# Rescheduling the routing goals, the FFN weight maximum and some filler work around the start of the expert pipeline

A Trainium2 kernel in raw Bass, reviewed for correctness before it was run.

## The reference

~~~python
import numpy as np
import jax
import jax.numpy as jnp
def _softmax(x, axis=-1):
    return jax.nn.softmax(x, axis=axis)
def _gelu(x):
    return jax.nn.gelu(x, approximate=True)
def _silu(x):
    return jax.nn.silu(x)
def _sigmoid(x):
    return jax.nn.sigmoid(x)
def _layernorm(x, axis=-1, eps=1e-05):
    m = jnp.mean(x, axis=axis, keepdims=True)
    v = jnp.var(x, axis=axis, keepdims=True)
    return (x - m) / jnp.sqrt(v + eps)
def _scatter_add(tgt, idx, src, axis=0):
    return tgt.at[idx].add(src)
def _segment_sum(src, seg, n):
    return jax.ops.segment_sum(src, seg, n)
kernel_name = 'mk_flamingo_gated_d2_seqx_r4_74d05b'
def setup_inputs(seed: int=0):
    np.random.seed(seed)
    _w = jnp.asarray
    def _rec_inputs():
        import jax
        import jax.numpy as jnp
        _rk = jax.random.key(seed)
        x = -0.0003929 + 0.9999 * jax.random.normal(jax.random.fold_in(_rk, 1), (8, 256, 256), jnp.float32)
        _lenS = 256 - jax.random.randint(jax.random.fold_in(_rk, 7), (8,), 0, max(1, 256 // 4) + 1, jnp.int32)
        _lenS2 = 120 - jax.random.randint(jax.random.fold_in(_rk, 8), (8,), 0, max(1, 120 // 4) + 1, jnp.int32)
        _ctx_512P = jax.random.normal(jax.random.fold_in(_rk, 11), (8, 16, 128), jnp.float32)
        _ctx_512c = jax.random.dirichlet(jax.random.fold_in(_rk, 511), 0.3 * jnp.ones((16,), jnp.float32), (8, 120))
        _ctx_512t = jnp.einsum('bsk,bkd->bsd', _ctx_512c, _ctx_512P)
        _ctx_512t = _ctx_512t * jax.lax.rsqrt(jnp.mean(jnp.square(_ctx_512t)) + 1e-12) * 0.953939
        ctx_512 = 4.13588e-05 + 0.999923 * (_ctx_512t + 0.3 * jax.random.normal(jax.random.fold_in(_rk, 611), (8, 120, 128), jnp.float32))
        _g = jax.random.normal(jax.random.fold_in(_rk, 9001), (2, 2), jnp.float32)
        _g = jnp.sign(_g) * jnp.maximum(jnp.abs(_g), 1.0) + (_g == 0) * 1.0
        g_xattn = _g[0]
        g_ffn = _g[1]
        return (x, ctx_512, g_xattn, g_ffn)
    x, ctx_512, g_xattn, g_ffn = _rec_inputs()
    def _L0_xattn_setup():
        import jax, jax.numpy as jnp
        import numpy as np
        B, LQ, LK = (8, 512, 512)
        QD, KD, VD = (256, 128, 128)
        key = jax.random.key(seed)
        ks = jax.random.split(key, 9)
        s = 0.02
        return {'query': jax.random.normal(ks[0], (B, LQ, QD), jnp.float32), 'key': jax.random.normal(ks[1], (B, LK, KD), jnp.float32), 'value': jax.random.normal(ks[2], (B, LK, VD), jnp.float32), 'Wq': jax.random.normal(ks[3], (QD, QD), jnp.float32) * s, 'bq': jnp.zeros((QD,), jnp.float32), 'Wk': jax.random.normal(ks[4], (KD, QD), jnp.float32) * s, 'bk': jnp.zeros((QD,), jnp.float32), 'Wv': jax.random.normal(ks[5], (VD, QD), jnp.float32) * s, 'bv': jnp.zeros((QD,), jnp.float32)}
    _L0_xattn_all = _L0_xattn_setup()
    _L0_xattn_in = {k: v for k, v in _L0_xattn_all.items() if k in ('Wq', 'bq', 'Wk', 'bk', 'Wv', 'bv')}
    del _L0_xattn_all
    def _L0_ffn_setup():
        import jax, jax.numpy as jnp
        import numpy as np
        B, S, D = (2, 512, 256)
        DFF = 512
        E_FFN = 8
        E_ZERO = 4
        E_TOT = E_FFN + E_ZERO
        TOP_K = 2
        key = jax.random.key(seed)
        k1, k2, k3, k4 = jax.random.split(key, 4)
        x = jax.random.normal(k1, (B, S, D), dtype=jnp.float32)
        gate_w = jax.random.normal(k2, (E_TOT, D), dtype=jnp.float32) * (1.0 / np.sqrt(D))
        expert_bias = jnp.zeros((E_TOT,), dtype=jnp.float32)
        w1 = jax.random.normal(k3, (E_FFN, DFF, D), dtype=jnp.float32) * (1.0 / np.sqrt(D))
        w2 = jax.random.normal(k4, (E_FFN, D, DFF), dtype=jnp.float32) * (1.0 / np.sqrt(DFF))
        return {'x': x, 'gate_w': gate_w, 'expert_bias': expert_bias, 'w1': w1, 'w2': w2}
    _L0_ffn_all = _L0_ffn_setup()
    _L0_ffn_in = {k: v for k, v in _L0_ffn_all.items() if k in ('gate_w', 'expert_bias', 'w1', 'w2')}
    del _L0_ffn_all
    def _L1_xattn_setup():
        import jax, jax.numpy as jnp
        import numpy as np
        HEADS = 16
        D_MODEL = 256
        IMG_MODEL = 128
        D_K = D_MODEL // HEADS
        key = jax.random.key(seed)
        ks = jax.random.split(key, 12)
        B, LQ, LKV = (8, 512, 256)
        s_dm = 1.0 / np.sqrt(D_MODEL)
        s_im = 1.0 / np.sqrt(IMG_MODEL)
        return {'q': jax.random.normal(ks[0], (B, LQ, D_MODEL), jnp.float32), 'k': jax.random.normal(ks[1], (B, LKV, IMG_MODEL), jnp.float32), 'v': jax.random.normal(ks[2], (B, LKV, IMG_MODEL), jnp.float32), 'Wq': jax.random.normal(ks[3], (D_MODEL, D_MODEL), jnp.float32) * s_dm, 'bq': jnp.zeros((D_MODEL,), jnp.float32), 'Wk': jax.random.normal(ks[4], (IMG_MODEL, D_MODEL), jnp.float32) * s_im, 'bk': jnp.zeros((D_MODEL,), jnp.float32), 'Wv': jax.random.normal(ks[5], (IMG_MODEL, D_MODEL), jnp.float32) * s_im, 'bv': jnp.zeros((D_MODEL,), jnp.float32), 'Wo': jax.random.normal(ks[6], (D_MODEL, D_MODEL), jnp.float32) * s_dm, 'bo': jnp.zeros((D_MODEL,), jnp.float32)}
    _L1_xattn_all = _L1_xattn_setup()
    _L1_xattn_in = {k: v for k, v in _L1_xattn_all.items() if k in ('Wq', 'bq', 'Wk', 'bk', 'Wv', 'bv', 'Wo', 'bo')}
    del _L1_xattn_all
    def _L1_ffn_setup():
        import jax, jax.numpy as jnp
        import numpy as np
        FP8_MAX = 448.0
        def quant_fp8(x):
            amax = jnp.max(jnp.abs(x)).astype(jnp.float32)
            scale = jnp.minimum(FP8_MAX / jnp.maximum(amax, 1e-12), FP8_MAX)
            x_fp8 = jnp.clip(x * scale, -FP8_MAX, FP8_MAX).astype(jnp.float8_e4m3fn)
            return (x_fp8, 1.0 / scale)
        key = jax.random.key(seed)
        k1, k2, k3 = jax.random.split(key, 3)
        B, S, IN, OUT = (4, 2048, 256, 256)
        input = jax.random.normal(k1, (B, S, IN), dtype=jnp.float32)
        bound = 1.0 / np.sqrt(IN)
        weight = jax.random.uniform(k2, (OUT, IN), dtype=jnp.float32, minval=-bound, maxval=bound)
        bias = jax.random.uniform(k3, (OUT,), dtype=jnp.float32, minval=-bound, maxval=bound)
        return {'input': input, 'weight': weight, 'bias': bias}
    _L1_ffn_all = _L1_ffn_setup()
    _L1_ffn_in = {k: v for k, v in _L1_ffn_all.items() if k in ('weight', 'bias')}
    del _L1_ffn_all
    return {'x': x, 'ctx_512': ctx_512, 'g_xattn': g_xattn, 'g_ffn': g_ffn, 'L0_xattn_Wq': _L0_xattn_in['Wq'], 'L0_xattn_bq': _L0_xattn_in['bq'], 'L0_xattn_Wk': _L0_xattn_in['Wk'], 'L0_xattn_bk': _L0_xattn_in['bk'], 'L0_xattn_Wv': _L0_xattn_in['Wv'], 'L0_xattn_bv': _L0_xattn_in['bv'], 'L0_ffn_gate_w': _L0_ffn_in['gate_w'], 'L0_ffn_expert_bias': _L0_ffn_in['expert_bias'], 'L0_ffn_w1': _L0_ffn_in['w1'], 'L0_ffn_w2': _L0_ffn_in['w2'], 'L1_xattn_Wq': _L1_xattn_in['Wq'], 'L1_xattn_bq': _L1_xattn_in['bq'], 'L1_xattn_Wk': _L1_xattn_in['Wk'], 'L1_xattn_bk': _L1_xattn_in['bk'], 'L1_xattn_Wv': _L1_xattn_in['Wv'], 'L1_xattn_bv': _L1_xattn_in['bv'], 'L1_xattn_Wo': _L1_xattn_in['Wo'], 'L1_xattn_bo': _L1_xattn_in['bo'], 'L1_ffn_weight': _L1_ffn_in['weight'], 'L1_ffn_bias': _L1_ffn_in['bias']}
def reference(x, ctx_512, g_xattn, g_ffn, L0_xattn_Wq, L0_xattn_bq, L0_xattn_Wk, L0_xattn_bk, L0_xattn_Wv, L0_xattn_bv, L0_ffn_gate_w, L0_ffn_expert_bias, L0_ffn_w1, L0_ffn_w2, L1_xattn_Wq, L1_xattn_bq, L1_xattn_Wk, L1_xattn_bk, L1_xattn_Wv, L1_xattn_bv, L1_xattn_Wo, L1_xattn_bo, L1_ffn_weight, L1_ffn_bias):
    import jax
    import jax.numpy as jnp
    def _L0_xattn_ref(query, key, value, Wq, bq, Wk, bk, Wv, bv):
        import jax, jax.numpy as jnp
        import numpy as np
        B, LQ, LK = (8, 512, 512)
        QD, KD, VD = (256, 128, 128)
        q = jnp.einsum('bld,de->ble', query, Wq) + bq
        k = jnp.einsum('bld,de->ble', key, Wk) + bk
        v = jnp.einsum('bld,de->ble', value, Wv) + bv
        scores = jnp.einsum('bqe,bke->bqk', q, k)
        attn = jax.nn.softmax(scores, axis=-1)
        out = jnp.einsum('bqk,bke->bqe', attn, v)
        return out
    def _L0_ffn_ref(x, gate_w, expert_bias, w1, w2):
        import jax, jax.numpy as jnp
        import numpy as np
        B, S, D = (2, 512, 256)
        DFF = 512
        E_FFN = 8
        E_ZERO = 4
        E_TOT = E_FFN + E_ZERO
        TOP_K = 2
        logits = jnp.einsum('btd,ed->bte', x, gate_w) + expert_bias
        topk_logits, topk_idx = jax.lax.top_k(logits, TOP_K)
        topk_w = jax.nn.softmax(topk_logits, axis=-1)
        onehot = jax.nn.one_hot(topk_idx, E_TOT, dtype=x.dtype)
        w = jnp.einsum('btk,btke->bte', topk_w, onehot)
        w_ffn = w[..., :E_FFN]
        w_zero = jnp.sum(w[..., E_FFN:], axis=-1)
        h = jax.nn.silu(jnp.einsum('btd,efd->btef', x, w1))
        y = jnp.einsum('btef,edf->bted', h, w2)
        out = jnp.einsum('bte,bted->btd', w_ffn, y) + w_zero[..., None] * x
        return out
    def _L1_xattn_ref(q, k, v, Wq, bq, Wk, bk, Wv, bv, Wo, bo):
        import jax, jax.numpy as jnp
        import numpy as np
        HEADS = 16
        D_MODEL = 256
        IMG_MODEL = 128
        D_K = D_MODEL // HEADS
        B, LQ, _ = q.shape
        LKV = k.shape[1]
        qh = (q @ Wq + bq).reshape(B, LQ, HEADS, D_K).transpose(0, 2, 1, 3)
        kh = (k @ Wk + bk).reshape(B, LKV, HEADS, D_K).transpose(0, 2, 1, 3)
        vh = (v @ Wv + bv).reshape(B, LKV, HEADS, D_K).transpose(0, 2, 1, 3)
        scale = 1.0 / np.sqrt(D_K)
        scores = jnp.einsum('bhqd,bhkd->bhqk', qh, kh) * scale
        attn = jax.nn.softmax(scores, axis=-1)
        out = jnp.einsum('bhqk,bhkd->bhqd', attn, vh)
        concat = out.transpose(0, 2, 1, 3).reshape(B, LQ, D_MODEL)
        return concat @ Wo + bo
    def _L1_ffn_ref(input, weight, bias):
        import jax, jax.numpy as jnp
        import numpy as np
        FP8_MAX = 448.0
        def quant_fp8(x):
            amax = jnp.max(jnp.abs(x)).astype(jnp.float32)
            scale = jnp.minimum(FP8_MAX / jnp.maximum(amax, 1e-12), FP8_MAX)
            x_fp8 = jnp.clip(x * scale, -FP8_MAX, FP8_MAX).astype(jnp.float8_e4m3fn)
            return (x_fp8, 1.0 / scale)
        prev_shape = input.shape
        x2d = input.reshape(-1, weight.shape[1])
        w_fp8, w_scale = quant_fp8(weight)
        x_fp8, x_scale = quant_fp8(x2d)
        acc = jnp.matmul(x_fp8.astype(jnp.float32), w_fp8.astype(jnp.float32).T)
        out2d = (acc * (x_scale * w_scale) + bias).astype(jnp.bfloat16)
        out = out2d.reshape(*prev_shape[:-1], weight.shape[0]).astype(input.dtype)
        return out
    x = x + jnp.tanh(g_xattn[0]) * _L0_xattn_ref(_layernorm(x, axis=-1), ctx_512, ctx_512, L0_xattn_Wq, L0_xattn_bq, L0_xattn_Wk, L0_xattn_bk, L0_xattn_Wv, L0_xattn_bv)
    x = x + jnp.tanh(g_ffn[0]) * _L0_ffn_ref(_layernorm(x, axis=-1), L0_ffn_gate_w, L0_ffn_expert_bias, L0_ffn_w1, L0_ffn_w2)
    x = x + jnp.tanh(g_xattn[1]) * _L1_xattn_ref(_layernorm(x, axis=-1), ctx_512, ctx_512, L1_xattn_Wq, L1_xattn_bq, L1_xattn_Wk, L1_xattn_bk, L1_xattn_Wv, L1_xattn_bv, L1_xattn_Wo, L1_xattn_bo)
    x = x + jnp.tanh(g_ffn[1]) * _L1_ffn_ref(_layernorm(x, axis=-1), L1_ffn_weight, L1_ffn_bias)
    return x
_drawn_inputs = setup_inputs
def setup_inputs(seed=0):
    import zlib
    import numpy as np
    out = dict(_drawn_inputs(seed))
    spreads = {'g_ffn': (-1.0, 0.2),
     'L0_xattn_bq': (0.0, 0.1),
     'L0_xattn_bk': (0.0, 0.8),
     'L0_xattn_bv': (0.0, 0.1),
     'L0_ffn_expert_bias': (0.0, 0.1),
     'L1_xattn_bq': (0.0, 0.315),
     'L1_xattn_bk': (0.0, 0.8),
     'L1_xattn_bv': (0.0, 0.1),
     'L1_xattn_bo': (0.0, 0.1)}
    factors = {}
    for name, (base, spread) in spreads.items():
        noise = np.random.default_rng([zlib.crc32(name.encode()), seed]).standard_normal(out[name].shape)
        drawn = base * np.exp(spread * noise) if base else spread * noise
        out[name] = jnp.asarray(drawn.astype(out[name].dtype))
    for name, factor in factors.items():
        out[name] = (out[name] * factor).astype(out[name].dtype)
    return out
~~~

## The kernel before

This version passed the check below.

Parts that the change does not touch are left out, as marked.

~~~python
import itertools
from contextlib import ExitStack
import concourse.bass as bass
import numpy as np
from concourse import mybir
ALU = mybir.AluOpType
ACT = mybir.ActivationFunctionType
AX = mybir.AxisListType.X
F32, F32R, BF16, F16, I32 = (mybir.dt.float32, mybir.dt.float32r, mybir.dt.bfloat16, mybir.dt.float16,
                             mybir.dt.int32)
P = 128
B, S, D = 8, 256, 256
LK = 120
U = S // P
TILES = B * U
XP = D + 2
KP = LK + 12
VP = D + 12
C = D // P
E_ALL, E_FFN, FF = 12, 8, 512
FC = FF // P
WE = C * FF + FC * D
CHUNK = 512
CHUNKS = E_FFN * WE // CHUNK
LOADS = 8
PER_LOAD = CHUNKS // LOADS
BLOCKS = 2 * TILES + E_FFN - 1
PAIRS = (BLOCKS + 1) // 2
Y_ROWS, ZEROS = 1 + 2 * TILES * P + 2 * P, 4 * CHUNK
HEADS, DK = 16, 16
NB = 4
HG = HEADS // NB
EPS = 1e-5
GATES = 32
FP8_MAX = 448.0
EXPONENT, HALF_BIT, LEAST = 0x7F800000, 0x00400000, 1.5 * 2.0 ** 14
BLOCK_UP, HALF_BLOCK = 1.5 * 2.0 ** 23 * P, (P - 1) / 2
class Chain:
    def __init__(self, eng, sem, tick):
        self.eng, self.sem, self.tick, self.n, self.seen = eng, sem, tick, 0, 0
    def mark(self, ins):
        ins.then_inc(self.sem, 1)
        self.n = self.n + 1
# ... lines 44 to 57 left out
def build(nc, x, ctxT, wq0T, wk0, wv0, bq0, bk0, bv0, gateT, gbias, wmoe, wq1, wk1, wv1, wo1,
          bq1, bk1, bv1, bo1, wfT, bf, gains, c_ident, c_tri, c_count, c_token, c_head, out):
    ctx = ExitStack()
    with ctx:
        HB = B // 2 * LK
        def sb(name, shape, dt=F32, stack=ctx):
            return stack.enter_context(nc.sbuf_tensor(name, shape, dt))
        def sem(name):
            return ctx.enter_context(nc.semaphore(name))
        two = [ctx.enter_context(nc.psum_tensor(f"two{i}", [P, 1024], F32)) for i in range(4)]
        bank = [two[i // 2][:, i % 2 * 512:i % 2 * 512 + 512] for i in range(8)]
        xn_d = nc.dram_tensor("xn_d", [1 + B * S, XP], F32).ap()
        y_d = nc.dram_tensor("y_d", [Y_ROWS, D], F32).ap()
# ... lines 71 to 116 left out
        XT = E_FFN * WE - ZEROS - B * C * S
# ... lines 118 to 257 left out
        WKT, MERGED, BIASES = 1, 2, 3
        WKT_KEPT, MERGED_KEPT = 1, 2
        WQ_CENTRED, BIASES_KEPT = 1, 2
# ... lines 261 to 266 left out
        (pairs_ok, rank_done, dif_ok, ex_ok, onerow_ok, onerow_used, slots_done, slots_kept, blocks_kept, goals_kept, iota_ok, zeroed) = sems(
            "pairs_ok rank_done dif_ok ex_ok onerow_ok onerow_used slots_done slots_kept blocks_kept goals_kept iota_ok "
            "zeroed")
        (xq_ok, xgT_done, xh_ok, xl_ok, h_done, th_ok, gate_ok, g_done, gh_ok, gl_ok, y_done, y_kept) = sems(
            "xq_ok xgT_done xh_ok xl_ok h_done th_ok gate_ok g_done gh_ok gl_ok y_done y_kept")
        (x2_ok, st2_ok, var2_ok, rstd2_ok, xn2_ok, xt_done, xt_ok, q_done, q_ok, ql_ok, kp_ok, know_ok, v_ok,
         sel_ok, s_done, max_ok, nmx_ok, nt_done, nmT_ok, st_done, e_ok, pv_done2, vT_ok, w_done, o_ok, ot_done, oT_ok,
         bo_ok, bv_done, wo_done, x3_ok, var3_ok, rstd3_ok, xn3_ok, amax_ok, vT_last, xc3_last, rowmax_ok,
         y_half, act_half, pe_half, dve_half, pool_half) = sems(
# ... lines 276 to 278 left out
            "y_half act_half pe_half dve_half pool_half")
        (red_ok, red_done, scale_ok, scale2_ok, one2_ok, sxn_ok, wf8_ok, ym_ok, yf_ok, yt_ok, y8_done, y8T_ok, acc_done,
         zf_ok, of_ok) = sems(
            "red_ok red_done scale_ok scale2_ok one2_ok sxn_ok wf8_ok ym_ok yf_ok yt_ok y8_done y8T_ok acc_done zf_ok "
            "of_ok")
        x_in = [sem(f"x_in{k}") for k in range(4)]
# ... lines 285 to 312 left out
        X_LOADS = ((0, 1), (1, 4), (4, 6), (6, 8))
# ... lines 314 to 318 left out
        BOTH, FIRST, SECOND = slice(0, 2), slice(0, 1), slice(1, 2)
# ... lines 320 to 334 left out
        IN_CON, IN_CST = 16 * 4, 16 * 5
# ... lines 336 to 339 left out
        FAR = 64 * P
# ... lines 341 to 343 left out
        AHEAD, ZERO_LOADS = 6, 1 + 2 * TILES * D // ZEROS
        PER_EXPERT = WE // CHUNK
        POOL_LOWS = CHUNKS - PER_EXPERT
        KEYS = [(0, 0), (1, 0), (2, 0), (0, 1), (1, 1), (2, 1)]
        def keys_bank(n):
            return bank[(6, 7, 2, 3, 1, 1)[n]][:, 0:HB]
        BY_TILE = TILES * E_ALL
# ... lines 351 to 353 left out
        def _(sp):
# ... lines 355 to 364 left out
            for m in range(LOADS):
# ... lines 366 to 373 left out
                if m == 0:
# ... lines 375 to 378 left out
                    sp.dma_start(bv1_sb[:], bv1.rearrange("o (c p) -> p (o c)", p=P),
                                 allow_slow_non_contiguous=True).then_inc(con_in, 16)
            sp.dma_start(wf_sb[:], wfT).then_inc(wf_in, 16)
            for b in range(B):
                sp.wait_ge(rstd1_ok, root_of(b, ROOTS1))
# ... lines 384 to 390 left out
            sp.wait_ge(y_done, BLOCKS)
            sp.dma_start(bf_sb[:], bf.partition_broadcast(3)).then_inc(wf_in, 16)
            for k in range(2):
                sp.wait_ge(y_stored[k], 16 * ((BLOCKS + 1 - k) // 2))
# ... lines 395 to 407 left out
        def _(pool):
# ... lines 409 to 425 left out
            def root0(k):
                lo, hi = ROOTS0[k]
                pool.wait_ge(var0_ok, hi)
                own.mark(pool.tensor_tensor(rstd0[:, lo:hi, :], var0[:, lo:hi, :], half[:, 0:hi - lo, :], ALU.pow))
                own.settle()
                pool.tensor_tensor(std0[:, lo:hi, :], var0[:, lo:hi, :], rstd0[:, lo:hi, :], ALU.mult).then_inc(rstd0_ok, 1)
            def root1(k):
# ... lines 433 to 435 left out
                rstd, less = x3[:, t, D], x3[:, t, D + 1]
                own.mark(pool.tensor_tensor(rstd, var1[:].rearrange("p b u -> p (b u)")[:, t], half[:].rearrange("p b u -> p (b u)")[:, 0:n], ALU.pow))
                own.settle()
                pool.tensor_tensor(less, less1[:].rearrange("p b u -> p (b u)")[:, t], rstd, ALU.mult).then_inc(rstd1_ok, 1)
            def low(n):
                pool.wait_ge(split_h, n + 1)
                c = cols(n, CHUNK)
                pool.tensor_tensor(wl[:, c], wl[:, c].bitcast(F32), wh[:, c], ALU.subtract).then_inc(split_l, 1)
            def lows(lo, hi):
                for n in range(lo, hi):
                    low(n)
            root0(0)
            root0(1)
            lows(0, 4)
            root0(2)
            lows(4, 6)
            root0(3)
            low(6)
            root1(0)
            lows(7, 10)
            root1(1)
            lows(10, 12)
            root1(2)
            lows(12, 14)
            root1(3)
            low(14)
            root1(4)
            lows(15, 18)
            root1(5)
            low(18)
            root1(6)
            low(19)
            root1(7)
            lows(20, 24)
            pool.wait_ge(slots_kept, 1)
            def gather(n):
                wait(pool, xq_ok, n - 1)
                pool.indirect_dma_start(xg[:, n % 2, :], None, xn_d, bass.IndirectOffsetOnAxis(
                    ap=slot_i[:, n:n + 1], axis=0)).then_inc(gathered[n % 2], 16)
            def scatter(n):
                pool.wait_ge(y_kept, n + 1)
                pool.indirect_dma_start(y_d, bass.IndirectOffsetOnAxis(ap=goal_i[:, n:n + 1], axis=0),
                                        y_sb[:, n % 2, :], None).then_inc(y_stored[n % 2], 16)
            for n in range(4):
                gather(n)
            lows(24, 26)
            gather(4)
            low(26)
            gather(5)
            low(27)
            pool.wait_ge(goals_kept, 1)
            pool.wait_ge(zeroed, 16 * ZERO_LOADS)
            for n in range(BLOCKS):
                if n + AHEAD < BLOCKS:
                    gather(n + AHEAD)
                scatter(n)
            def inverse(rstd_t, var_t, less_t, out_sem):
                own.mark(pool.tensor_tensor(rstd_t, var_t, half[:, 0, :], ALU.pow))
                own.settle()
                pool.tensor_tensor(less_t, less_t, rstd_t, ALU.mult).then_inc(out_sem, 1)
# ... lines 496 to 504 left out
            def split_keys(b):
                wait(pool, know_ok, b)
                own.mark(pool.tensor_copy(kpart[:, 0].bitcast(F32R), kt1[:, cols(b, C * LK)]))
                own.settle()
                pool.tensor_tensor(kpart[:, 1], kt1[:, cols(b, C * LK)], kpart[:, 0], ALU.subtract).then_inc(kp_ok, 1)
# ... lines 510 to 520 left out
            pool.wait_ge(var2_ok, 1)
            own.mark(pool.tensor_tensor(rstd2[:, 0, 1:2], var2[:, 0, 1:2], half[:, 0, 0:1], ALU.pow))
            own.settle()
            pool.tensor_tensor(less2[:, 0, 1:2], less2[:, 0, 1:2], rstd2[:, 0, 1:2], ALU.mult).then_inc(rstd2_ok, 1)
# ... lines 525 to 532 left out
        def _(act):
# ... lines 534 to 658 left out
            nc.scalar.activation(cols_are[:], count[:, 0:BLOCKS].unsqueeze(2).to_broadcast([P, BLOCKS, 2]), ACT.Copy,
                                 scale=float(P))
            for k in range(2):
                ins = nc.scalar.activation(token16[:, cols(k, TILES // 2), :].rearrange("p t k -> p (t k)"),
# ... lines 663 to 701 left out
            def keep_y(i, k):
                wait(act, y_done, 2 * i + k + 1)
                wait(act, y_stored[k], 16 * i)
                nc.scalar.activation(y_sb[:, k, :], bank[6 + k][:, 0:D], ACT.Copy).then_inc(y_kept, 1)
            def slot(i, k):
                if live(i, k, 4):
                    xh_of(*ahead_of(i, k, 4))
# ... lines 709 to 714 left out
                if live(i, k, 2):
                    gh_of(*ahead_of(i, k, 2))
            def pair(i):
                slot(i, 0)
                slot(i, 1)
# ... lines 720 to 854 left out
            def scaled_up(b):
# ... lines 856 to 858 left out
                nc.scalar.activation(ym[:, b % 4, :], xn_sb[:, cols(b, U * D)], ACT.Abs,
                                     scale=red[:, 12:13]).then_inc(ym_ok, 1)
            def copy_y8T(b):
                act.wait_ge(y8_done, b + 1)
                wait(act, acc_done, b - 1)
                nc.scalar.activation(y8T[:, b % 2, :], bank[2 + b % 2][:], ACT.Copy, scale=-1.0).then_inc(y8T_ok, 1)
            def rescale(b):
                act.wait_ge(acc_done, b + 1)
                wait(act, of_ok, b - 1)
                nc.scalar.activation(zf[:, b % 2, :], bank[4 + b % 4][:], ACT.Copy, scale=red[:, 13:14]).then_inc(zf_ok, 1)
            act.wait_ge(scale_ok, 1)
            scaled_up(0)
# ... lines 871 to 895 left out
        def _(dve):
# ... lines 897 to 899 left out
            def spreads(b, stat_t, mean_t):
                for u in range(U):
                    ins = dve.bn_stats(stat_t[:, u, :], tile_of(b, u))
                own.mark(ins)
                own.settle()
                for u in range(U):
                    ins = dve.bn_aggr(mean_t[:, b, u, 0:2], stat_t[:, u, :])
                own.mark(ins)
                own.settle()
            def stats0(b):
                x_here(dve, b)
                spreads(b, stat0, mean0)
                dve.tensor_reduce(var0[:, b, :], mean0[:, b, :, 1:3], AX, ALU.add).then_inc(var0_ok, 1)
            def sum_queries():
                dve.wait_ge(wq_in, 32)
                own.mark(dve.tensor_reduce(wsum[:], wq0_sb[:], AX, ALU.add))
                own.settle()
                own.mark(dve.tensor_scalar(wless[:], wsum[:], -1.0 / D, None, ALU.mult))
                own.settle()
            def centre_queries():
# ... lines 920 to 930 left out
            def values_by_gate():
                dve.wait_ge(wvg_done, 1)
                own.mark(dve.tensor_scalar(bvg[:, D:VP], bank[4][:, E_ALL:2 * E_ALL], gain[:, 0:1], None, ALU.mult))
                dve.tensor_scalar(vg[:, D:VP], bank[4][:, 0:E_ALL], gain[:, 0:1], None, ALU.mult).then_inc(vg_ok, 1)
                own.settle()
# ... lines 936 to 946 left out
            def max0_of(b):
                dve.wait_ge(scores_done, b + 1)
                wait(dve, exp_done, b - 1)
                at = bank[6 + b % 2][:, 0:U * KP].rearrange("p (u k) -> p u k", u=U)
                own.mark(dve.tensor_reduce(lowest[:, b % 2, :], at[:, :, 0:LK], AX, ALU.max, negate=True))
                dve.tensor_copy(xgate[:, b], at[:, :, LK:KP])
                own.settle()
# ... lines 954 to 957 left out
            def add_x1(b):
                dve.wait_ge(pv_done, b + 1)
                at = two[1][:].rearrange("p (u n) -> p u n", u=U)
                own.mark(dve.reciprocal(rsum[:], at[:, :, VP]))
                own.settle()
                for u in range(U):
# ... lines 964 to 969 left out
            def stats1(b):
                dve.wait_ge(x1_done, b + 1)
                spreads(b, stat1, mean1)
                dve.tensor_reduce(less1[:, b, :], mean1[:, b, :, 0:1], AX, ALU.max, negate=True)
                dve.tensor_reduce(var1[:, b, :], mean1[:, b, :, 1:3], AX, ALU.add).then_inc(var1_ok, 1)
            dve.wait_ge(set_up, 1)
            def then(ins):
                own.mark(ins)
                own.settle()
            def wide(ap, n):
# ... lines 980 to 988 left out
            def highest(k, src):
                then(dve.tensor_reduce(top[:, k], src, AX, ALU.max))
            def mark_highest(k, src):
                then(dve.tensor_tensor(marked, src, wide(top[:, k], E_ALL), ALU.is_equal))
                then(dve.scalar_tensor_tensor(marked, marked, -64.0, over(count[:, 0:E_ALL], TILES), ALU.mult, ALU.add))
            def keep_first(k):
                then(dve.tensor_reduce(pick[:], marked, AX, ALU.min))
                then(dve.tensor_tensor(hot[:, k], marked, wide(pick[:], E_ALL), ALU.is_equal))
            def leave():
                then(dve.scalar_tensor_tensor(logits, hot[:, 0], -3.0e38, logits, ALU.mult, ALU.add))
# ... lines 999 to 1008 left out
            dve.wait_ge(cst_in, IN_CST)
            dve.tensor_tensor(before[:], over(count[:, 0:E_FFN], E_FFN), wide(count[:, 0:E_FFN], E_FFN), ALU.is_lt)
            max0_of(0)
            stats0(4)
# ... lines 1013 to 1058 left out
            then(dve.tensor_reduce(valid[:].rearrange("p k t -> p (k t)"),
                                   hot[:].rearrange("p k t e -> p (k t) e")[:, :, 0:E_FFN], AX, ALU.add))
            dve.tensor_scalar(prod[:, :, :, E_FFN], valid[:], -1.0, -float(FAR), ALU.add, ALU.mult)
            dve.wait_ge(rank_done, 1)
            ranks = bank[2][:, 0:P].rearrange("p (t e) -> p t e", e=E_FFN)
            then(dve.tensor_scalar(rows_up[:], bank[2][:, P:P + E_FFN], HALF_BLOCK, BLOCK_UP, ALU.add, ALU.add))
            then(dve.tensor_scalar(rows_up[:], rows_up[:], BLOCK_UP + P, None, ALU.max))
            then(dve.scalar_tensor_tensor(ahead[:], over(rows_up[:], E_FFN), -BLOCK_UP, before[:], ALU.add, ALU.mult))
            then(dve.tensor_reduce(first[:], ahead[:], AX, ALU.add))
            then(dve.tensor_tensor(place[:], over(first[:], TILES), ranks, ALU.add))
            then(dve.tensor_tensor(prod[:, :, :, 0:E_FFN], hot[:, :, :, 0:E_FFN],
                                   place[:].unsqueeze(1).to_broadcast([P, 2, TILES, E_FFN]), ALU.mult))
            then(dve.tensor_reduce(pos[:], prod[:].rearrange("p k t e -> p (k t) e"), AX, ALU.add))
            then(dve.tensor_scalar(up[:], pos[:], -HALF_BLOCK, BLOCK_UP, ALU.add, ALU.add))
            dve.tensor_scalar(col[:].rearrange("p t k -> p (t k)"), up[:], -BLOCK_UP, None, ALU.add)
            then(dve.scalar_tensor_tensor(row[:].rearrange("p t k -> p (t k)"), up[:], -BLOCK_UP, pos[:], ALU.add,
                                          ALU.subtract))
            def by_two(ap, n, m):
                return ap.unsqueeze(2).to_broadcast([P, n, m, 2])
            dve.wait_ge(iota_ok, 1)
            then(dve.tensor_tensor(onecol[:], cols_are[:].unsqueeze(1).to_broadcast([P, TILES, BLOCKS, 2]),
                                   by_two(col[:], TILES, BLOCKS), ALU.is_equal))
            then(dve.tensor_tensor(tokcol[:], onecol[:], by_two(token16[:], TILES, BLOCKS), ALU.mult))
            for n in range(4):
                wait(dve, onerow_used, n - 1)
                dve.tensor_tensor(onerow[:, n % 2], rows_are[:].unsqueeze(1).to_broadcast([P, 4, P, 2]),
                                  by_two(row[:, 4 * n:4 * n + 4], 4, P), ALU.is_equal).then_inc(onerow_ok, 1)
            dve.wait_ge(xn_stored, 16 * B)
            dve.tensor_scalar(spare[:], token[:, 0:2], 2.0 * TILES * P + 1.0, None, ALU.add)
            then(dve.scalar_tensor_tensor(cmp[:], over(first[:, 1:E_FFN], BLOCKS + 4), 1.0 / P,
                                          wide(count[:, 0:BLOCKS + 4], E_FFN - 1), ALU.mult, ALU.is_le))
            dve.wait_ge(slots_done, 1)
            dve.tensor_reduce(slot_i[:], bank[3][:, 0:BLOCKS].unsqueeze(2), AX, ALU.max,
                              apply_absolute_value=True).then_inc(slots_kept, 1)
            dve.tensor_scalar(second[:], bank[3][:, 0:BLOCKS], 0.0, float(TILES * P), ALU.is_lt, ALU.mult)
            for k in range(2):
                dve.tensor_scalar(unused[:, k::2], bank[3][:, k:BLOCKS:2], 0.0, spare[:, k:k + 1], ALU.is_equal, ALU.mult)
            then(dve.tensor_reduce(blk[:], cmp[:], AX, ALU.add))
            for k, n in enumerate((1, 3, 4)):
                ins = dve.scalar_tensor_tensor(blk_i[:] if k == 2 else blks[:, k, :], blk[:, n:n + BLOCKS:2],
                                               float(E_FFN ** (k + 1)), blks[:, k - 1, :] if k else blk[:, 0:BLOCKS:2],
                                               ALU.mult, ALU.add)
                if k < 2:
                    then(ins)
            ins.then_inc(blocks_kept, 1)
            then(dve.tensor_tensor(second[:], second[:], unused[:], ALU.add))
            dve.wait_ge(slots_kept, 1)
            dve.tensor_tensor(goal_i[:], slot_i[:], second[:], ALU.add).then_inc(goals_kept, 1)
            dve.wait_ge(wf_in, 16)
            dve.tensor_reduce(red[:, 1:2], wf_sb[:], AX, ALU.max, apply_absolute_value=True).then_inc(red_ok, 1)
            def low(n):
                dve.wait_ge(split_h, n + 1)
                c = cols(n, CHUNK)
                own.mark(dve.tensor_tensor(wl[:, c], wl[:, c].bitcast(F32), wh[:, c], ALU.subtract))
            for n in range(POOL_LOWS, CHUNKS):
                low(n)
            dve.wait_ge(red_done, 1)
            own.mark(dve.tensor_reduce(red[:, 3:4], bank[4][:, 0:P], AX, ALU.max))
            def weights(part):
                if part == 0:
                    dve.wait_ge(ex_ok, 1)
                    then(dve.tensor_scalar(dif[:], ex[:], 1.0, None, ALU.add))
                    then(dve.reciprocal(wgt[:, 0, :], dif[:]))
                    then(dve.tensor_tensor(wgt[:, 1, :], wgt[:, 0, :], ex[:], ALU.mult))
                    then(dve.tensor_tensor(wval[:], wgt[:], valid[:], ALU.mult))
                elif part == 1:
                    then(dve.tensor_scalar(cw[:], wval[:].rearrange("p k t -> p (k t)"), gain[:, 1:2], 0.5, ALU.mult, ALU.mult))
                    then(dve.tensor_tensor(wgt[:], wgt[:], wval[:], ALU.subtract))
                    then(dve.tensor_tensor(cz[:], wgt[:, 0, :], wgt[:, 1, :], ALU.add))
                    then(dve.tensor_scalar(cz[:], cz[:], gain[:, 1:2], None, ALU.mult))
                else:
                    dve.tensor_tensor(add_x[:], cz[:], x3[:, :, D + 1], ALU.mult)
                    then(dve.tensor_tensor(keep_x[:], cz[:], x3[:, :, D], ALU.mult))
                    then(dve.tensor_scalar(keep_x[:], keep_x[:], 1.0, None, ALU.add))
            def scale_of_wf():
                own.settle()
                then(dve.tensor_scalar(red[:, 3:4], red[:, 3:4], 1e-12, None, ALU.max))
                then(dve.reciprocal(red[:, 5:6], red[:, 3:4]))
                then(dve.tensor_scalar(red[:, 7:8], red[:, 5:6], FP8_MAX, FP8_MAX, ALU.mult, ALU.min))
                then(dve.reciprocal(red[:, 9:10], red[:, 7:8]))
            def xl_of(i, k):
                wait(dve, xh_ok, 2 * i + k + 1)
                dve.tensor_tensor(xl[:, k, :], bank[k][:, 0:D], xh[:, k, :], ALU.subtract).then_inc(xl_ok, 1)
            def gate_of(i, k):
                wait(dve, th_ok, 2 * i + k + 1)
                wait(dve, g_done, 2 * i + k - 1)
                dve.scalar_tensor_tensor(gate[:, k, :], th[:], 1.0, bank[2 + k][:], ALU.add, ALU.mult).then_inc(gate_ok, 1)
            def gl_of(i, k):
                wait(dve, gh_ok, 2 * i + k + 1)
                dve.tensor_tensor(gl[:, k, :], bank[4 + k][:], gh[:, k, :], ALU.subtract).then_inc(gl_ok, 1)
            def slot(i, k):
                if live(i, k, 4):
                    xl_of(*ahead_of(i, k, 4))
                if live(i, k, 3):
                    gate_of(*ahead_of(i, k, 3))
                if live(i, k, 2):
                    gl_of(*ahead_of(i, k, 2))
            def pair(i):
                slot(i, 0)
                slot(i, 1)
            def pair_xz(i):
                for k in range(2):
                    slot(i, k)
                    t = 2 * i + (k - 4)
                    dve.tensor_scalar(x_tile(t), x_tile(t), keep_x[:, cols(t, 1)], add_x[:, cols(t, 1)], ALU.mult, ALU.add)
            pair(-2)
            pair(-1)
            for n, (i, k) in enumerate(((0, 0), (0, 1), (1, 0), (1, 1))):
                slot(i, k)
                if n < 3:
                    weights(n)
                else:
                    scale_of_wf()
            with dve.Fori(2, B + 2) as i:
                pair_xz(i)
            with dve.Fori(B + 2, PAIRS - 3) as i:
                pair(i)
            for i in range(PAIRS - 3, PAIRS):
                pair(i)
            def combine(b, u):
                t = x_tile(2 * b + u)
                if (b, u) == (0, 0):
                    dve.wait_ge(y_half, 16)
                else:
                    dve.wait_ge(y_here[b % 2], 16 * (b // 2 + 1))
                for k in range(2):
                    ins = dve.scalar_tensor_tensor(t, yg[:, b % 2, k, u, :], cw[:, cols((2 * b + u) + k * TILES, 1)], t,
                                                   ALU.mult, ALU.add)
                    if k == 0:
                        then(ins)
                ins.then_inc(x2_ok, 1)
# ... lines 1190 to 1219 left out
            def maxima(b, u, p):
                dve.wait_ge(s_done, 2 * b + u + 1)
                src = ring(ring_of_scores(b, u) + p)[:].rearrange("p (j n) -> p j n", j=2)[:, :, 0:HG * LK]
                dve.tensor_reduce(nm[:, u, 2 * HG * p:2 * HG * (p + 1)].rearrange("p (j h) -> p j h", j=2),
                                  src.rearrange("p j (h k) -> p j h k", k=LK), AX, ALU.max, negate=True).then_inc(max_ok, 1)
            def split_max(b):
                dve.wait_ge(max_ok, 4 * b + 4)
# ... lines 1227 to 1261 left out
            def largest_of(b):
                dve.wait_ge(xn3_ok, b + 1)
                dve.tensor_reduce(amx[:, b:b + 1], xn_sb[:, cols(b, U * D)], AX, ALU.max,
                                  apply_absolute_value=True).then_inc(amax_ok, 1)
            def quantise_wf():
                then(dve.tensor_scalar(wf_sb[:], wf_sb[:], red[:, 7:8], None, ALU.mult))
                then(dve.tensor_scalar(wfm[:], wf_sb[:], 2.0 ** 20, None, ALU.mult))
                then(dve.tensor_scalar(wfe[:], wfm[:].bitcast(I32), EXPONENT, HALF_BIT, ALU.bitwise_and, ALU.bitwise_or))
                then(dve.scalar_tensor_tensor(wf_sb[:], wfe[:].bitcast(F32), LEAST, wf_sb[:], ALU.max, ALU.add))
                dve.scalar_tensor_tensor(wf8[:], wfe[:].bitcast(F32), LEAST, wf_sb[:], ALU.max,
                                         ALU.subtract).then_inc(wf8_ok, 1)
            quantise_wf()
# ... lines 1274 to 1284 left out
            heads = ident[:].rearrange("p (j i k) -> p j i k", j=NB, k=2)[:, :, 0:NB, :]
            then(dve.tensor_reduce(own_col[:], heads, AX, ALU.add))
            then(dve.tensor_reduce(own_head[:], own_col[:].rearrange("p j i -> p i j"), AX, ALU.add))
            dve.tensor_copy(sel[:], wide(own_head[:], LK)).then_inc(sel_ok, 1)
            def copy_last_values():
# ... lines 1290 to 1292 left out
            def largest_of_last():
                for u in range(U):
                    dve.wait_ge(xc3_last, u + 1)
                    ins = dve.tensor_reduce(rowmax[:, u:u + 1], xn_sb[:, cols(2 * (B - 1) + u, D)], AX, ALU.max,
                                            apply_absolute_value=True)
                ins.then_inc(rowmax_ok, 1)
                dve.wait_ge(rowmax_ok, 1)
                dve.wait_ge(rstd3_ok, B)
                dve.tensor_tensor(amx[:, B - 1:B + 1], rowmax[:], rstd3[:, (B - 1) % 2, :], ALU.mult).then_inc(amax_ok, 1)
            def split_bf():
                dve.wait_ge(wf_in, 32)
                then(dve.tensor_scalar(bfp[:], bf_sb[:], red[0:3, 7:8], None, ALU.mult))
                then(dve.tensor_copy(bfh[:], bfp[:]))
                dve.scalar_tensor_tensor(bfn[0:3, :], bfh[:].bitcast(F32), ident[0:3, 1:2], bfp[:], ALU.mult, ALU.subtract)
# ... lines 1307 to 1360 left out
            dve.wait_ge(amax_ok, B + 1)
            dve.tensor_reduce(red[:, 0:1], amx[:], AX, ALU.max, apply_absolute_value=True).then_inc(red_ok, 1)
            dve.wait_ge(red_done, 2)
            then(dve.tensor_reduce(red[:, 2:3], bank[0][:, 0:P], AX, ALU.max))
            then(dve.reciprocal(red[:, 4:5], red[:, 2:3]))
# ... lines 1366 to 1368 left out
            def floored(b):
                dve.wait_ge(ym_ok, b + 1)
                dve.tensor_scalar(ym[:, b % 4, :], ym[:, b % 4, :], LEAST, None, ALU.max).then_inc(yf_ok, 1)
            def push(b):
                dve.wait_ge(yf_ok, b + 1)
# ... lines 1374 to 1390 left out
            own.settle()
            dve.tensor_scalar(red[:, 13:14], red[:, 8:9], red[:, 9:10], None, ALU.mult).then_inc(scale2_ok, 1)
            floored(2)
            push(2)
# ... lines 1395 to 1411 left out
        def _(pe):
# ... lines 1413 to 1527 left out
            def products1(lo, hi):
                for n, (what, m, h) in list(enumerate(P1))[lo:hi]:
# ... lines 1530 to 1543 left out
                    ins.then_inc(p1_mm, 1)
            def busy(dst, n):
                for _ in range(n):
                    pe.matmul(dst, wh[:, 0:P], wh[:, 0:CHUNK], start=True, stop=True, skip_group_check=True)
# ... lines 1548 to 1584 left out
            attend(3)
            scores0(5)
            transpose_prob(4)
            transpose_x0(6)
            values0(5)
            attend(4)
            scores0(6)
            transpose_prob(5)
            transpose_x0(7)
            values0(6)
            attend(5)
            scores0(7)
            transpose_prob(6)
            values0(7)
            attend(6)
            transpose_prob(7)
            attend(7)
            def whole(c, n, b):
                pe.wait_ge(red_ok, n)
                pe.transpose(bank[b][:, 0:P], red[:, c:c + 1].to_broadcast([P, P]), ident[:]).then_inc(red_done, 1)
            products1(0, 3)
            pe.wait_ge(x1_done, B)
            busy(bank[3], 2)
            products1(3, 9)
            busy(bank[3], 8)
            pe.wait_ge(pairs_ok, 1)
            pm, W = pairs[:].rearrange("p t e -> p (t e)"), P + E_FFN
            pe.matmul(bank[2][:, 0:W], tri[:, 0:P], pm, start=True, stop=False, skip_group_check=True)
            for n in range(1, TILES + 1):
                ins = pe.matmul(bank[2][:, n * E_FFN:W], tri[:, P:2 * P], pm[:, 0:W - n * E_FFN], start=False,
                                stop=n == TILES, skip_group_check=True)
            ins.then_inc(rank_done, 1)
            products1(9, len(P1))
            busy(bank[5], 16)
            for n in range(4):
                pe.wait_ge(onerow_ok, n + 1)
                for m in range(8):
                    ins = pe.matmul(bank[3][:, 0:BLOCKS], onerow[:, n % 2, m // 2, :, m % 2],
                                    tokcol[:, 4 * n + m // 2, :, m % 2], start=(n == m == 0), stop=(n == 3 and m == 7))
                ins.then_inc(onerow_used if n < 3 else slots_done, 1)
                if n < 3:
                    busy(bank[5], 1)
            def experts(i):
                e = pe.value_load(blk_i[0:1, cols(i, 1)], min_val=0, max_val=E_FFN ** 4 - 1)
                return [e // E_FFN ** k % E_FFN * WE for k in range(4)]
            busy(bank[5], 8)
            pe.wait_ge(blocks_kept, 1)
            e0, e1 = experts(0), experts(1)
            busy(bank[5], 4)
            whole(1, 1, 4)
            busy(bank[5], 4)
            pe.wait_ge(p1_act, len(P1))
            def wait_y(i, k):
                wait(pe, gl_ok, 2 * i + k + 1)
                wait(pe, y_kept, 2 * i + k - 1)
            def y_part(k, e, n):
                c, part = n // 3, n % 3
                a = slice(c * P, (c + 1) * P)
                ins = pe.matmul(bank[6 + k][:, 0:D], (gl if part == 2 else gh)[:, k, a],
                                (wl if part == 1 else wh)[:, bass.ds(e + (C * FF + c * D), D)], start=n == 0,
                                stop=n == 3 * FC - 1)
                if n == 3 * FC - 1:
                    ins.then_inc(y_done, 1)
            def wait_h(i, k):
                if isinstance(i, int) and 2 * i + k < E_FFN:
                    pe.wait_ge(split_l, min(PER_EXPERT * (2 * i + k + 1), POOL_LOWS))
                wait(pe, xl_ok, 2 * i + k + 1)
                wait(pe, gate_ok, 2 * i + k - 1)
            def h_part(k, e, n):
                c, part = n // 3, n % 3
                ins = pe.matmul(bank[2 + k][:], (xl if part == 2 else xh)[:, k, c * P:(c + 1) * P],
                                (wl if part == 1 else wh)[:, bass.ds(e + c * FF, FF)], start=n == 0, stop=n == 3 * C - 1)
                if n == 3 * C - 1:
                    ins.then_inc(h_done, 1)
            def wait_x(i, k):
# ... lines 1660 to 1668 left out
            def g_part(k, c):
                ins = pe.transpose(bank[4 + k][:, c * P:(c + 1) * P], gate[:, k, c * P:(c + 1) * P], ident[:])
                if c == FC - 1:
                    ins.then_inc(g_done, 1)
            def mix(i, k, e_y, e_h):
                y, h, x, g = live(i, k, 0), live(i, k, 3), live(i, k, 4), live(i, k, 2)
                (hi, hk), (xi, xk), (gi, gk) = ahead_of(i, k, 3), ahead_of(i, k, 4), ahead_of(i, k, 2)
                if x:
                    wait_x(xi, xk)
                    for c in range(C):
                        x_part(xk, c)
                if h:
                    wait_h(hi, hk)
                for n in range(3 * C):
                    if h:
                        h_part(hk, e_h, n)
                    if y:
                        if n == 0:
                            wait_y(i, k)
                        y_part(k, e_y, 2 * n)
                        y_part(k, e_y, 2 * n + 1)
                if g:
                    wait_g(gi, gk)
                    for c in range(FC):
                        g_part(gk, c)
            def pair(i):
                e = experts(i)
                for k in range(2):
                    mix(i, k, e[k], e[2 + k])
            mix(-2, 0, None, None)
            for s, e in ((-3, e0[0]), (-2, e0[1]), (-1, e1[0])):
                mix(s // 2, s % 2, None, e)
            for i in range(3):
                pair(i)
            with pe.Fori(3, PAIRS - 3) as i:
                pair(i)
            for i in range(PAIRS - 3, PAIRS):
                pair(i)
            def transpose_x(b):
                pe.wait_ge(xn2_ok, b + 1)
                wait(pe, vT_ok, 2 * (b - 1))
                for c in range(C):
                    for u in range(U):
                        ins = pe.transpose(bank[0][:, c * S + u * P:c * S + u * P + P],
                                           xq2[:, b % 2, u, c * P:(c + 1) * P], ident[:])
                ins.then_inc(xt_done, 1)
            def transpose_half(u, n, xn_sem, out_sem):
                pe.wait_ge(xn_sem, n)
                for c in range(C):
                    ins = pe.transpose(bank[u][:, c * S + u * P:c * S + u * P + P], xq2[:, 0, u, c * P:(c + 1) * P], ident[:])
                ins.then_inc(out_sem, 1)
            def queries_half(u, n, xT_sem, out_sem):
                pe.wait_ge(xT_sem, n)
                for m in range(C):
                    for c in range(C):
                        ins = pe.matmul(bank[u][:, m * S + u * P:m * S + u * P + P], wq1_sb[:, c, m * P:(m + 1) * P],
# ... lines 1725 to 1975 left out
def kernel(**inputs):
# ... lines 1977 to 1986 left out
    arrays = dict(
# ... lines 1988 to 1990 left out
        gateT=chunked(a["L0_ffn_gate_w"].T), gbias=np.tile(a["L0_ffn_expert_bias"], U),
# ... lines 1992 to 1997 left out
        c_count=np.tile(np.arange(P, dtype=np.float32), (P, 1)),
# ... lines 1999 to 2003 left out
    for name in arrays:
        arrays[name] = np.ascontiguousarray(arrays[name])
        args[name] = nc.dram_tensor(f"in_{name}", arrays[name].shape, mybir.dt.from_np(arrays[name].dtype),
                                    kind="ExternalInput").ap()
    out = nc.dram_tensor("out_x", (B * S, D), F32, kind="ExternalOutput").ap()
# ... lines 2009 to 2012 left out
~~~

## The change

The change shortens the path from the routing result to the first expert matmul. On the Vector engine, the scatter goals (`second`, `unused`, `goal_i`) and the FFN weight maximum move behind the first two `xl_of` calls, so that `blocks_kept` fires sooner and the expert pipeline starts earlier. The Tensor engine transposes that maximum into bank 7 between two `mix` calls instead of into bank 4 before them. Filler matmuls and one Pool `low` are shifted to match.

~~~diff
--- before.py
+++ after.py
@@ -462,10 +462,10 @@
             root1(4)
             lows(15, 18)
             root1(5)
             low(18)
+            low(19)
             root1(6)
-            low(19)
             root1(7)
             lows(20, 24)
             pool.wait_ge(slots_kept, 1)
             def gather(n):
@@ -1089,32 +1089,22 @@
                                           wide(count[:, 0:BLOCKS + 4], E_FFN - 1), ALU.mult, ALU.is_le))
             dve.wait_ge(slots_done, 1)
             dve.tensor_reduce(slot_i[:], bank[3][:, 0:BLOCKS].unsqueeze(2), AX, ALU.max,
                               apply_absolute_value=True).then_inc(slots_kept, 1)
-            dve.tensor_scalar(second[:], bank[3][:, 0:BLOCKS], 0.0, float(TILES * P), ALU.is_lt, ALU.mult)
-            for k in range(2):
-                dve.tensor_scalar(unused[:, k::2], bank[3][:, k:BLOCKS:2], 0.0, spare[:, k:k + 1], ALU.is_equal, ALU.mult)
             then(dve.tensor_reduce(blk[:], cmp[:], AX, ALU.add))
             for k, n in enumerate((1, 3, 4)):
                 ins = dve.scalar_tensor_tensor(blk_i[:] if k == 2 else blks[:, k, :], blk[:, n:n + BLOCKS:2],
                                                float(E_FFN ** (k + 1)), blks[:, k - 1, :] if k else blk[:, 0:BLOCKS:2],
                                                ALU.mult, ALU.add)
                 if k < 2:
                     then(ins)
             ins.then_inc(blocks_kept, 1)
-            then(dve.tensor_tensor(second[:], second[:], unused[:], ALU.add))
-            dve.wait_ge(slots_kept, 1)
-            dve.tensor_tensor(goal_i[:], slot_i[:], second[:], ALU.add).then_inc(goals_kept, 1)
-            dve.wait_ge(wf_in, 16)
-            dve.tensor_reduce(red[:, 1:2], wf_sb[:], AX, ALU.max, apply_absolute_value=True).then_inc(red_ok, 1)
             def low(n):
                 dve.wait_ge(split_h, n + 1)
                 c = cols(n, CHUNK)
                 own.mark(dve.tensor_tensor(wl[:, c], wl[:, c].bitcast(F32), wh[:, c], ALU.subtract))
             for n in range(POOL_LOWS, CHUNKS):
                 low(n)
-            dve.wait_ge(red_done, 1)
-            own.mark(dve.tensor_reduce(red[:, 3:4], bank[4][:, 0:P], AX, ALU.max))
             def weights(part):
                 if part == 0:
                     dve.wait_ge(ex_ok, 1)
                     then(dve.tensor_scalar(dif[:], ex[:], 1.0, None, ALU.add))
@@ -1160,10 +1150,23 @@
                 for k in range(2):
                     slot(i, k)
                     t = 2 * i + (k - 4)
                     dve.tensor_scalar(x_tile(t), x_tile(t), keep_x[:, cols(t, 1)], add_x[:, cols(t, 1)], ALU.mult, ALU.add)
-            pair(-2)
-            pair(-1)
+            xl_of(0, 0)
+            xl_of(0, 1)
+            dve.tensor_scalar(second[:], bank[3][:, 0:BLOCKS], 0.0, float(TILES * P), ALU.is_lt, ALU.mult)
+            for k in range(2):
+                dve.tensor_scalar(unused[:, k::2], bank[3][:, k:BLOCKS:2], 0.0, spare[:, k:k + 1], ALU.is_equal, ALU.mult)
+            then(dve.tensor_tensor(second[:], second[:], unused[:], ALU.add))
+            dve.wait_ge(slots_kept, 1)
+            dve.tensor_tensor(goal_i[:], slot_i[:], second[:], ALU.add).then_inc(goals_kept, 1)
+            dve.wait_ge(wf_in, 16)
+            dve.tensor_reduce(red[:, 1:2], wf_sb[:], AX, ALU.max, apply_absolute_value=True).then_inc(red_ok, 1)
+            gate_of(0, 0)
+            slot(-1, 0)
+            dve.wait_ge(red_done, 1)
+            own.mark(dve.tensor_reduce(red[:, 3:4], bank[7][:, 0:P], AX, ALU.max))
+            slot(-1, 1)
             for n, (i, k) in enumerate(((0, 0), (0, 1), (1, 0), (1, 1))):
                 slot(i, k)
                 if n < 3:
                     weights(n)
@@ -1605,9 +1608,9 @@
             products1(0, 3)
             pe.wait_ge(x1_done, B)
             busy(bank[3], 2)
             products1(3, 9)
-            busy(bank[3], 8)
+            busy(bank[3], 13)
             pe.wait_ge(pairs_ok, 1)
             pm, W = pairs[:].rearrange("p t e -> p (t e)"), P + E_FFN
             pe.matmul(bank[2][:, 0:W], tri[:, 0:P], pm, start=True, stop=False, skip_group_check=True)
             for n in range(1, TILES + 1):
@@ -1629,11 +1632,9 @@
                 return [e // E_FFN ** k % E_FFN * WE for k in range(4)]
             busy(bank[5], 8)
             pe.wait_ge(blocks_kept, 1)
             e0, e1 = experts(0), experts(1)
-            busy(bank[5], 4)
-            whole(1, 1, 4)
-            busy(bank[5], 4)
+            busy(bank[5], 5)
             pe.wait_ge(p1_act, len(P1))
             def wait_y(i, k):
                 wait(pe, gl_ok, 2 * i + k + 1)
                 wait(pe, y_kept, 2 * i + k - 1)
@@ -1695,10 +1696,12 @@
                 e = experts(i)
                 for k in range(2):
                     mix(i, k, e[k], e[2 + k])
             mix(-2, 0, None, None)
-            for s, e in ((-3, e0[0]), (-2, e0[1]), (-1, e1[0])):
-                mix(s // 2, s % 2, None, e)
+            mix(-2, 1, None, e0[0])
+            mix(-1, 0, None, e0[1])
+            whole(1, 1, 7)
+            mix(-1, 1, None, e1[0])
             for i in range(3):
                 pair(i)
             with pe.Fori(3, PAIRS - 3) as i:
                 pair(i)
~~~

## The check

The check is the build for the chip, then a run in the instruction-level simulator with its race detector on. The run must end, and the outputs must be finite and agree with the reference within bounds. The ways it can end:

A. it passes
B. a data race: two accesses to the same memory (SBUF, PSUM or DRAM) that nothing orders, a PSUM bank conflict among them
C. a semaphore race: a wait that different increments can meet, or an increment or clear that is not ordered with a wait and can change what the wait sees
D. deadlock or hang: instructions wait on each other for ever, whether the build finds the cycle, the simulator stops, or the run times out
E. NaN or inf turns up in an output or on the way
F. wrong values: finite, but they differ from the reference by more than the check allows
G. a read of memory that was never written or still holds another tile's data, or an access out of bounds
H. the build refuses the kernel: no space, an operand or instruction that the hardware rules do not allow, or a check of the builder such as low-precision accumulation
I. the chip stops the program with an error

## The review, before the run

**1. Same-engine reads of `second` and `unused` (highest risk).** The new block runs these in a row:
- `dve.tensor_scalar(second[:], ...)`
- two `dve.tensor_scalar(unused[:, k::2], ...)`
- `then(dve.tensor_tensor(second[:], second[:], unused[:], ALU.add))`

`then` marks and settles after its own instruction, so nothing waits between the three writers and the add. In the old order, `then(dve.tensor_reduce(blk[:], ...))` followed the writers, and its settle covered them. Two more settles came before the add.

That cover is gone: the add reads what the immediately preceding instruction wrote. The Trainium skill's VectorE page says the DRAIN does not make a same-engine read-after-write safe without a semaphore. The kernel obeys that everywhere else; it even waits for `slots_kept` before DVE rereads its own `slot_i`. This is an unordered RAW on both tensors.

**2. Bank 3.** `second` and `unused` read `bank[3][:, 0:BLOCKS]`, with BLOCKS = 39. They used to precede `blocks_kept`, on which PE waits before any expert work. They now follow `xl_of(0, 1)`, whose increment brings `xl_ok` to 2.

On PE, `mix(-1, 0, None, e0[1])` handles h for index -2 + 3 = 1, which is block (0, 1). So `h_part` writes all of `bank[2 + 1]` = bank 3. Its guards in `wait_h(0, 1)` are:
- `split_l` >= 8, incremented by Pool;
- `xl_ok` >= 2, already satisfied before DVE reads bank 3;
- `gate_ok` >= 0, which is vacuous.

The x part of block 2 needs a gather, which depends on `slots_kept`. From the names and visible guards it should otherwise need only earlier `xl_ok`. `whole(1, 1, 7)`, which does wait on later DVE work, comes after this `mix`. Nothing orders PE's write after the three DVE reads. Timing may favour DVE, because block 0's six matmuls come first, but that is not an ordering.

**3. Bank 7 for `whole`.** The earlier key products are covered by `p1_act`. The next writer is y of block 1 in `mix(0, 1)`, guarded by `gl_ok` >= 2. That increment is in `slot(-1, 1)`, after DVE's read of bank 7. Safe. Leaving bank 4 is right, since `g_part` for block 0 writes it in `mix(-1, 0)`.

**4. Counts and cycles.** The unrolled DVE calls match the old `pair(-2)` and `pair(-1)`: xl 0, xl 1, gate 0, `slot(-1, 0)`, `slot(-1, 1)`.
- `red_ok` 1 needs `xl_of(0, 1)`, which needs `x_part` of block 1 in `mix(-2, 1)`, before `whole`.
- `gate_of(0, 0)` needs h of block 0 from the same `mix`.
- `slot(-1, 0)` needs x 2, h 1 and g 0, all from `mix(-1, 0)`.
- `red_done` follows that `mix`, and DVE waits for it before `slot(-1, 1)`.
- Pool's `goals_kept` wait follows its first six gathers, so the DVE delay closes no cycle.

**5. Pool order.** `low(19)` now precedes `root1(6)`. It could hang only if ACT's twentieth split waited on that root. The visible `rstd1_ok` waiter is SP, so this looks safe, although ACT's split code is hidden.

**6. `red[:, 3:4]`.** It is marked, and `scale_of_wf` settles before reading it. Safe.

**7. Fillers.** `busy(bank[3], 13)` still precedes the slot matmuls, whose first has `start` set. Bank 5 only loses filler. Shapes, dtypes and arithmetic of the moved lines are unchanged.

Least trust: the `second`/`unused` block after `xl_of(0, 1)`, which carries both unordered pairs.

Chances: A 4%, B 90%, C 1%, D 2%, E 0.5%, F 1%, G 0.5%, H 0.5%, I 0.5%.

Forecast: B.

## The result

The version failed with a data race.

~~~text
RaceCondition: Single-core race (core 0)
READ(second) without proper synchronization with prior op WRITE(second) which is DVE instruction #230, but this READ is only synchronized with DVE instructions through #223.
Prior Instruction I-1883 : DVE TensorScalarPtr out=[dt.float32@second_set:[[39, 128], [1, 39]]] in=[dt.float32@two1_set+512:[[1024, 128], [1, 39]], 0, 2048] op0=AluOpType.is_lt reverse0=False op1=AluOpType.mult reverse1=False apply_transpose=False is_tensor_scalar_addr=False is_scalar_tensor_tensor=False is_tensor_tensor_scan=False negate_second_output=False 
Current Instruction I-1886 : DVE TensorTensor out=[dt.float32@second_set:[[39, 128], [1, 39]]] in=[dt.float32@second_set:[[39, 128], [1, 39]], dt.float32@unused_set:[[39, 128], [1, 39]]] op=AluOpType.add  update:S[dve_own]++1
~~~

## The repair

A later version passed the same check. Against the failing version:

~~~diff
--- before.py
+++ after.py
@@ -1092,18 +1092,22 @@
                               apply_absolute_value=True).then_inc(slots_kept, 1)
             then(dve.tensor_reduce(blk[:], cmp[:], AX, ALU.add))
             for k, n in enumerate((1, 3, 4)):
                 ins = dve.scalar_tensor_tensor(blk_i[:] if k == 2 else blks[:, k, :], blk[:, n:n + BLOCKS:2],
                                                float(E_FFN ** (k + 1)), blks[:, k - 1, :] if k else blk[:, 0:BLOCKS:2],
                                                ALU.mult, ALU.add)
                 if k < 2:
                     then(ins)
             ins.then_inc(blocks_kept, 1)
+            dve.tensor_scalar(second[:], bank[3][:, 0:BLOCKS], 0.0, float(TILES * P), ALU.is_lt, ALU.mult)
+            for k in range(2):
+                ins = dve.tensor_scalar(unused[:, k::2], bank[3][:, k:BLOCKS:2], 0.0, spare[:, k:k + 1], ALU.is_equal, ALU.mult)
+            own.mark(ins)
             def low(n):
                 dve.wait_ge(split_h, n + 1)
                 c = cols(n, CHUNK)
                 own.mark(dve.tensor_tensor(wl[:, c], wl[:, c].bitcast(F32), wh[:, c], ALU.subtract))
             for n in range(POOL_LOWS, CHUNKS):
                 low(n)
             def weights(part):
                 if part == 0:
                     dve.wait_ge(ex_ok, 1)
@@ -1147,21 +1151,19 @@
                 slot(i, 0)
                 slot(i, 1)
             def pair_xz(i):
                 for k in range(2):
                     slot(i, k)
                     t = 2 * i + (k - 4)
                     dve.tensor_scalar(x_tile(t), x_tile(t), keep_x[:, cols(t, 1)], add_x[:, cols(t, 1)], ALU.mult, ALU.add)
             xl_of(0, 0)
             xl_of(0, 1)
-            dve.tensor_scalar(second[:], bank[3][:, 0:BLOCKS], 0.0, float(TILES * P), ALU.is_lt, ALU.mult)
-            for k in range(2):
-                dve.tensor_scalar(unused[:, k::2], bank[3][:, k:BLOCKS:2], 0.0, spare[:, k:k + 1], ALU.is_equal, ALU.mult)
+            own.settle()
             then(dve.tensor_tensor(second[:], second[:], unused[:], ALU.add))
             dve.wait_ge(slots_kept, 1)
             dve.tensor_tensor(goal_i[:], slot_i[:], second[:], ALU.add).then_inc(goals_kept, 1)
             dve.wait_ge(wf_in, 16)
             dve.tensor_reduce(red[:, 1:2], wf_sb[:], AX, ALU.max, apply_absolute_value=True).then_inc(red_ok, 1)
             gate_of(0, 0)
             slot(-1, 0)
             dve.wait_ge(red_done, 1)
             own.mark(dve.tensor_reduce(red[:, 3:4], bank[7][:, 0:P], AX, ALU.max))
~~~

## Which parts matter

Each of these was run through the same check:

- only the part of the repair at lines 1101 to 1101 (from `def low(n):`) of the failing version: failed with a data race ("RaceCondition: Single-core race (core 0) / WRITE(second) without proper synchronization with prior op WRITE(second) which is DVE instruction #224, but this WRITE is only synchronized with DVE instructions through #223. / Prior Instruction I-1871 : DVE TensorScalarPtr out=[dt.float32@second_set:[[39, 128], [1, 39]]] in=[dt.float32@two1_set+512:[[1024, 128], [1, 39]], 0, 2048] op0=AluOpType.is_lt reverse0=False op1=AluOpType.mult reverse1=False apply_transpose=False is_tensor_scalar_addr=False is_scalar_tensor_tensor=False is_tensor_tensor_scan=False negat")
- only the part of the repair at lines 1156 to 1158 (from `dve.tensor_scalar(second[:], bank[3][:, 0:BLOCKS], 0.0, float(TILES * `) of the failing version: read memory that it had not written, or went out of bounds ("RuntimeError: Attempt to read data for sbuf tensor second (id: 107) accessed memory that's potentially conflicting with /   - prob (line 64, ")

## Why

The fault is in the block that the change places after `xl_of(0, 1)`. `dve.tensor_scalar(second[:], ...)` writes `second` and two `dve.tensor_scalar(unused[:, k::2], ...)` write `unused`. Then `then(dve.tensor_tensor(second[:], second[:], unused[:], ALU.add))` reads both. `then` marks and settles after its own instruction. None of the three writers is marked, and DVE waits on nothing between them and the add.

Before the change, `then(dve.tensor_reduce(blk[:], cmp[:], AX, ALU.add))` followed those writers, and its settle covered them. Two more settles in the `blks` loop came before the add. The new place has no such instruction.

The tool's numbers fit. I-1883 is the write of `second`, I-1884 and I-1885 fit the two writes of `unused`, and I-1886 is the add. In the run of the first part alone, the early write of `second` is #224. It stands directly after the last `scalar_tensor_tensor` of the `blks` loop, so that instruction is #223.

From there to the late write stand four `low` instructions (PER_EXPERT = 2048 / 512 = 4) and two `xl_of`. That is six instructions, which makes the late write #230, as reported.

The remaining order "through #223" matches `ins.then_inc(blocks_kept, 1)`. PE waits for `blocks_kept`, and DVE's `xl_of` waits for `xh_ok`, which lies further down that chain. Part of the chain is in lines left out. The four `low` are marked, but nothing settles them before the add.

The repair moves the three writers to just after `blocks_kept`, puts `own.mark(ins)` on the last of them, and puts `own.settle()` after `xl_of(0, 1)`, before the add. The body of `settle` is left out; as the kernel uses it, this is a real semaphore wait on work that finishes earlier in DVE's order, so it cures the race and does not only silence the check. Marking only the last of several writers is also what `spreads` does.

The partial runs show that both places are needed:
- With only the early block, the late writes remain. The late write of `second` collides with #224, again synchronised only through #223.
- With only the later edit, the writers are gone. The read of `second` then meets bytes that the tool ties to `prob`.

The `low(19)` order, the `busy` counts, the `mix` unrolling and `whole(1, 1, 7)` with its read of `bank[7]` have nothing to do with the failure. The repair leaves them as they are, and that version passes.

A mark on the second `unused` write and a settle directly before the add, without the move, would remove the reported pair (not run). It may not be enough. After `xl_of(0, 1)` the count `xl_ok` is 2. PE's h for block 1 writes `bank[3]` with `wait_h` asking for `xl_ok` >= 2, `split_l` >= 8 and `gate_ok` >= 0. None of these waits for DVE's late reads of `bank[3]`.

Whether the checker would report that pair is not settled: the message shown names one race only, and `wait_x` is left out. The repair places the reads of `bank[3]` before both `xl_of`, so the second `xl_ok` increment now comes after them in DVE's order.

## On a chip

It may do harm: the Trainium skill's VectorE page reports stale reads between two consecutive Vector instructions with no semaphore, measured in forms other than this one, and the add directly follows the write of the odd columns of `unused`, so wrong entries could reach `goal_i` and send scattered rows elsewhere. The pair that the tool names is less exposed, because two instructions lie between the write of `second` and the add, and that page measured one intervening instruction as enough to remove the effect. No chip run of this kernel is shown.

## The review in hindsight

The review was right in letter and cause. The deciding step was asking what had covered the writers before the move. It found the settle of `then(dve.tensor_reduce(blk[:], ...))` and noted that `then` settles only after its own instruction.

Its phrase "the add reads what the immediately preceding instruction wrote" is exact only for the odd columns of `unused`. `second`, which the tool names, was written three instructions earlier. The conclusion holds for both, since the checker wants a wait and not distance.

Its second pair, PE's `h_part` on bank 3 against DVE's late reads, follows from the visible guards but was not reported by any run. The repair also removes it by moving the reads ahead of `xl_of(0, 1)`. The places it closed as safe (bank 7, `red_done`, the Pool order, the fillers) remain unchanged in the version that passed.

## What to carry to other kernels

When instructions move within one engine's stream, list every settle or wait that stood between each producer and its consumer at the old place, including those that belonged to unrelated neighbours, and check that one which covers the producer stands there at the new place. A helper that waits after its own instruction does not protect that instruction's inputs. In this repair a mark on the last Vector producer, with the settle just before the consumer, lets other work fill the gap, and the check passed; DMAs do not finish in issue order, so check that the wait counts each of them. Move or delete the old producers together with the new ones, for half the edit here gave a second race or a read of bytes that the tool ties to `prob`.
